# A change to a kernel

A Trainium2 kernel in raw Bass. Each change is traced through the code before it is run; then its result is given, and at the end why.

## The inputs

From the reference program:

~~~python
kernel_name = 'mk_gnn_preln_d1_gnn_r64_c80b62'
~~~

The reference program's inputs, by name, type and shape:

~~~text
x: float32 [50000, 128]
src: int32 [12500]
dst: int32 [12500]
edge_attr_3: float32 [12500, 3]
edge_attr_32: float32 [12500, 32]
edge_attr_5: float32 [12500, 5]
L0_gnn_w_rs: float32 [32, 128]
L0_gnn_w_rp: float32 [32, 128]
L0_gnn_w_rd: float32 [32, 128]
L0_gnn_w_pp: float32 [128, 256]
L0_gnn_w_pd: float32 [128, 256]
L0_gnn_res_w1: float32 [5, 128, 128]
L0_gnn_res_b1: float32 [5, 128]
L0_gnn_res_w2: float32 [5, 128, 128]
L0_gnn_res_b2: float32 [5, 128]
L0_gnn_res_wout: float32 [5, 128, 128]
~~~

## The kernel

This version passes the check below. Parts that the changes do not touch are left out, as marked.

~~~python
import concourse.bass as bass
from concourse import mybir
from contextlib import ExitStack
class Step:
    def __init__(self, i, c, unroll, total):
        if isinstance(i, int):
            i, c = 0, i * unroll + c
        self.i, self.c, self.unroll, self.total = i, c, unroll, total
        self.peeled = isinstance(i, int)
    def live(self, lag=0):
        return not self.peeled or 0 <= self.c - lag < self.total
    def has(self, lag):
        return not self.peeled or self.c - lag >= 0
    def n(self, lag=0):
        return self.i * self.unroll + (self.c - lag)
    def slot(self, lag=0):
        return (self.c - lag) % self.unroll
    def uses(self, lag=0):
# ... lines 19 to 31 left out
def load_group(eng, by_src, er, nxt, s, start, V, R, TB, done):
    def tiles(dram_rows):
        return dram_rows.rearrange("(t r) w -> r t w", r=R)
    P = er.shape[0]
    W = by_src.shape[1]
    eng.dma_start(er[V:P, s, :, 0:W], tiles(by_src[bass.ds(start + 1, TB * R), :])).then_inc(done, 16)
    eng.dma_start(er[0:V, s, :, 0:W], tiles(by_src[bass.ds(start, TB * R), :])[0].partition_broadcast(V)).then_inc(done, 16)
# ... lines 39 to 44 left out
def gnn_kernel(nc, x, src, dst, attr3, attr32, attr5, w_rs, w_rp, w_rd, w_pp, w_pd,
# ... lines 46 to 50 left out
    P = 128
    N, F = x.shape
    E = src.shape[0]
    NRBF, NP3, ND5, NMLP = attr32.shape[1], attr3.shape[1], attr5.shape[1], w1.shape[0]
    EPS = 1e-5
    TB = 4
    BLOCK = TB * P
# ... lines 58 to 68 stand in the diff
    G = -(-(-(-E // R)) // TB)
    ROWS = G * TB * R
    C_P, C_ONE, C_D, C_RBF = 0, V, 2 * V, 3 * V
    KT = C_RBF + NRBF
    W = 2 + KT
    SRC_ROWS = max(ROWS + 2, P * T + 1)
    PAD = N
    LOW = 256
    xb_view = lambda row, dram: dram[row, :].rearrange("(p t) f -> p t f", t=TB)
    ctx = ExitStack()
    with ctx:
# ... lines 80 to 83 left out
        by_low = nc.dram_tensor("edges_by_low", [P * T, W], fp32, kind="Internal").ap()
        by_src = nc.dram_tensor("edges_by_src", [SRC_ROWS, W], fp32, kind="Internal").ap()
        ysum = nc.dram_tensor("node_sums", [N + P, F], fp32, kind="Internal").ap()
        ident = sb("ident", [P, P])
        ident_h = sb("ident_h", [P, P], bf16)
        before_h = sb("before_h", [P, P], bf16)
        ones_h = sb("ones_h", [P, P], bf16)
        digits_h = sb("digits_h", [P, LOW], bf16)
        column = sb("column", [P, LOW])
        part = sb("part", [P, 1])
        trash = sb("trash", [P, 1])
        is_real = sb("is_real", [P, 1])
        neghalf = sb("neghalf", [P, TB])
        unit = sb("unit", [V, TB, KT])
        p_rows = sb("p_rows", [P, 1])
        d_rows = sb("d_rows", [P, 1])
        below = sb("below", [P, 1])
        w1_sb = sb("w1_sb", [P, NMLP, F])
        w2_sb = sb("w2_sb", [P, NMLP, F])
        wo_sb = sb("wo_sb", [P, NMLP, F])
# ... lines 104 to 108 left out
        zeros = sb("zeros", [P, 4 * F])
        psum = [ctx.enter_context(nc.psum_tensor(f"bank{i}", [P, 512], fp32)) for i in range(8)]
# ... lines 111 to 113 left out
        stats = sb("stats", [P, 4, TB, 6])
# ... lines 115 to 128 left out
        def psb(name, shape, dt=fp32):
            return own.enter_context(nc.sbuf_tensor(name, shape, dt))
        def psem(name):
            return own.enter_context(nc.semaphore(name))
        pay = psb("pay", [P, T, W])
        st_src = psb("st_src", [P, T], i32)
# ... lines 135 to 139 left out
        digit_f = psb("digit_f", [P, T])
        onehot = psb("onehot", [P, T, LOW], bf16)
        counts_h = psb("counts_h", [P, LOW], bf16)
        total = psb("total", [P, LOW])
        upto = psb("upto", [P, LOW])
        base = psb("base", [P, LOW])
        picked = psb("picked", [P, CH, LOW], bf16)
        rank_f = psb("rank_f", [P, T])
        rank_i = psb("rank_i", [P, T], i32)
# ... lines 149 to 154 stand in the diff
        rnorm = psb("rnorm", [P, 2, 4 * TB])
        nbias = psb("nbias", [P, 2, 4 * TB])
        padrow = psb("padrow", [P, 3, W])
        leadrow = psb("leadrow", [1, W])
        groups = []
        at = P * T + 1
# ... lines 161 to 167 left out
        def load_parts(dram, tile, eng, s, per):
            n = 0
            cut = FULL_P // 16 * 16
            flat = dram.rearrange("e c -> (e c)") if len(dram.shape) == 2 else dram
            for lo, hi, size in ((0, cut, T), (cut, FULL_P, T), (FULL_P, FULL_P + 1, REST)):
                if hi > lo and size:
                    first = lo * T * per
                    eng.dma_start(tile[lo:hi, 0:size * per],
                                  flat[first:first + (hi - lo) * size * per].rearrange("(p c) -> p c", p=hi - lo)).then_inc(s, 16)
                    n += 1
            return n
# ... lines 179 to 197 stand in the diff
            stored = [sem(f"n_stored{i}") for i in range(4)]
            st_done, ln_done, xc_done, nrm_v, nrm_a = (sem("n_" + s) for s in (
                "stats_done", "norm_steps_done", "centred", "rectified_by_vector", "rectified_by_scalar"))
            xT_done, s1_done, a_done, s2_done, b_done, s3_done, o_done, row_done = (sem("n_" + s) for s in (
                "xT_done", "s1_done", "a_done", "s2_done", "b_done", "s3_done", "o_done", "row_done"))
# ... lines 203 to 210 stand in the diff
            s_scan = psem("scan_steps")
            def at(b):
                return slice(N - BLOCK, N) if b == NB - 1 else slice(b * BLOCK, (b + 1) * BLOCK)
# ... lines 214 to 234 stand in the diff
                        c = ps.chunk(k, half)
                        if c is not None:
                            return ps, c, half
                return None
            with nc.Block() as block:
                @block.sync
                def _(sp):
# ... lines 242 to 248 stand in the diff
                        s = b % 4
                        sp.wait_ge(row_done, b + 1)
# ... lines 251 to 279 stand in the diff
                            sp.dma_start(wr_sb[C_RBF:KT, 1, :], w_rd).then_inc(s_w2, 16)
                            sp.dma_start(wr_sb[C_RBF:KT, 2, :], w_rs).then_inc(s_w2, 16)
                        if k == 10:
                            sp.dma_start(by_src[0:1, :], leadrow[:, :]).then_inc(s_init, 16)
                            for row, parts, each in groups:
                                sp.dma_start(by_src[row:row + parts * each, :].rearrange("(p t) w -> p t w", t=each),
                                             padrow[0:parts, 0:each, :]).then_inc(s_init, 16)
# ... lines 287 to 308 stand in the diff
                            t = c * CH + j
                            nc.gpsimd.indirect_dma_start(
                                out=ps.dram, out_offset=bass.IndirectOffsetOnAxis(ap=rank_i[:, t:t + 1], axis=0),
                                in_=pay[:, t, :], in_offset=None).then_inc(s_scat[j], 16)
                    nc.gpsimd.iota(column[:, :], [[1, LOW]], base=0, channel_multiplier=0,
                                   allow_small_or_imprecise_dtypes=True)
# ... lines 315 to 321 stand in the diff
                    nc.gpsimd.memset(st32[:, :, :], 0.0).then_inc(s_staged, 1)
                    nc.gpsimd.memset(ones_h[:, :], 1.0)
                    nc.gpsimd.memset(earlier[:, :, :], 0.0).then_inc(s_cst, 1)
                    pool.wait_ge(s_cst, 2)
# ... lines 326 to 331 left out
                    nc.gpsimd.memset(nxt[:, :, :], 0).then_inc(s_cst, 1)
                    pool.wait_ge(s_cst, 3)
                    nc.gpsimd.memset(padrow[:, :, 0:1].bitcast(i32), PAD)
                    nc.gpsimd.memset(leadrow[:, 0:1].bitcast(i32), PAD + 1).then_inc(s_cst, 1)
# ... lines 336 to 342 stand in the diff
                    nc.gpsimd.tensor_copy(pay[:, :, 2 + C_P:2 + C_P + NP3], st3[:, :, :])
                    nc.gpsimd.tensor_copy(pay[:, :, 2 + C_D:2 + C_D + ND5], st5[:, :, :])
                    nc.gpsimd.tensor_copy(pay[:, :, 2 + C_RBF:W], st32[:, :, :])
                    nc.gpsimd.memset(er[:, :, :, W:2 + P], 0.0).then_inc(s_pay, 1)
                    pool.wait_ge(s_pay, 2)
                    for c in range(CHUNKS):
                        scatter(passes[0], c)
# ... lines 350 to 356 stand in the diff
                        scatter(passes[1], c)
# ... lines 358 to 363 stand in the diff
                @block.vector
                def _(dve):
                    def stats(b, lo, hi):
                        s = b % NX
                        if lo == 0:
                            dve.wait_ge(x_in[s], 16 * (b // NX + 1))
                        for j in range(lo, hi):
                            last = nc.vector.bn_stats(stat[:, b % 16, j, :], xin[:, s, j, :])
                        if hi == TB:
                            last.then_inc(st_done, 1)
                    def ln_part(B, part):
# ... lines 375 to 382 left out
                        if part == 0:
                            dve.wait_ge(st_done, b + n)
                            V_.tensor_tensor(t[1], st[:, :, 1], st[:, :, 4], ALU.subtract).then_inc(ln_done, 1)
                            V_.tensor_tensor(t[0], st[:, :, 1], st[:, :, 4], ALU.add).then_inc(ln_done, 1)
                            V_.tensor_tensor(t[2], st[:, :, 2], st[:, :, 5], ALU.add).then_inc(ln_done, 1)
                        elif part == 1:
                            after(2)
                            V_.tensor_tensor(t[1], t[1], t[1], ALU.mult).then_inc(ln_done, 1)
                            V_.tensor_scalar(mean, t[0], 0.5, None, ALU.mult).then_inc(ln_done, 1)
                            after(4)
                            V_.scalar_tensor_tensor(out=t[1], in0=t[1], scalar=F / 4.0, in1=t[2], op0=ALU.mult, op1=ALU.add).then_inc(ln_done, 1)
                        elif part == 2:
                            after(6)
                            V_.tensor_scalar(t[2], t[1], 1.0 / F, EPS, ALU.mult, ALU.add).then_inc(ln_done, 1)
                            V_.tensor_scalar(t[3], t[1], -0.5 / F, -0.5 * EPS, ALU.mult, ALU.add).then_inc(ln_done, 1)
                            after(7)
                            V_.tensor_single_scalar(t[4].bitcast(i32), t[2].bitcast(i32), 1, op=ALU.arith_shift_right).then_inc(ln_done, 1)
                        elif part == 3:
                            after(9)
                            V_.tensor_scalar(t[5].bitcast(i32), t[4].bitcast(i32), -1.0, float(0x5f3759df), ALU.mult, ALU.add).then_inc(ln_done, 1)
                            after(10)
                            V_.tensor_tensor(t[0], t[5], t[5], ALU.mult).then_inc(ln_done, 1)
                        elif part == 4:
                            after(11)
                            V_.tensor_tensor(t[0], t[0], t[3], ALU.mult).then_inc(ln_done, 1)
                            after(12)
                            V_.scalar_tensor_tensor(out=t[5], in0=t[0], scalar=1.5, in1=t[5], op0=ALU.add, op1=ALU.mult).then_inc(ln_done, 1)
                        elif part == 5:
                            after(13)
                            V_.tensor_tensor(t[0], t[5], t[5], ALU.mult).then_inc(ln_done, 1)
                            after(14)
                            V_.tensor_tensor(t[0], t[0], t[3], ALU.mult).then_inc(ln_done, 1)
                        elif part == 6:
                            after(15)
                            V_.scalar_tensor_tensor(out=t[5], in0=t[0], scalar=1.5, in1=t[5], op0=ALU.add, op1=ALU.mult).then_inc(ln_done, 1)
                            after(16)
                            V_.tensor_tensor(t[0], t[5], t[5], ALU.mult).then_inc(ln_done, 1)
                            after(17)
                            V_.tensor_tensor(t[0], t[0], t[3], ALU.mult).then_inc(ln_done, 1)
                        elif part == 7:
                            after(18)
# ... lines 424 to 435 stand in the diff
                            if b >= 4:
                                dve.wait_ge(xT_done, b - 3)
# ... lines 438 to 447 stand in the diff
                    def digits(ps):
                        n = ps.n
                        if n == 0:
                            dve.wait_ge(s_src, 16 * N_SRC)
                            nc.vector.tensor_single_scalar(digit_i[:, :], st_src[:, :], LOW - 1, op=ALU.bitwise_and).then_inc(s_digit, 1)
                        else:
                            dve.wait_ge(s_back, 16)
                            nc.vector.tensor_single_scalar(digit_i[:, :], pay[:, :, 0].bitcast(i32), LOW.bit_length() - 1,
# ... lines 456 to 465 stand in the diff
                        nc.vector.tensor_tensor(equal[:, :, :, :], equal[:, :, :, :],
                                                earlier[:, :, :].unsqueeze(1).to_broadcast([P, CHUNKS, CH, CH]), ALU.mult).then_inc(s_digit, 1)
# ... lines 468 to 476 stand in the diff
                        dve.wait_ge(s_scan, 2 * ps.n + 1)
                        nc.vector.tensor_tensor_scan(upto[:, :], total[:, :], zeros[:, 0:LOW], 0.0, ALU.add, ALU.add).then_inc(s_scan, 1)
                        dve.wait_ge(s_scan, 2 * ps.n + 2)
                        nc.vector.tensor_tensor(base[:, :], upto[:, :], total[:, :], ALU.subtract).then_inc(s_base, 1)
                    def picks(ps, c, half):
                        n = ps.n
                        dve.wait_ge(s_run, n * CHUNKS + c + 1)
                        for j in ((0, 1, 2, 3), (4, 5, 6))[half]:
                            t = c * CH + j
# ... lines 486 to 491 stand in the diff
                            dve.wait_ge(s_corr, n + 1)
                            nc.vector.scalar_tensor_tensor(out=rank_i[:, cols], in0=rank_f[:, cols], scalar=float(n), in1=corr[:, cols],
                                                           op0=ALU.add, op1=ALU.add).then_inc(s_rank, 1)
                    n_chain = [0]
                    def link(ins):
                        n_chain[0] += 1
                        ins.then_inc(s_dve, 1)
# ... lines 499 to 559 stand in the diff
                        if b < NB and TB - by_scalar(b) <= j < TB:
                            B = batch_of(b)
                            q, i, s = B % 2, (b - batches[B][0]) * TB + j, b % NX
                            act.wait_ge(ln_done, (B + 1) * LN_OPS)
                            if b >= 4:
                                act.wait_ge(xT_done, b - 3)
                            ins = nc.scalar.activation(xn[:, b % 4, j, :], xin[:, s, j, :], ACT.Relu,
# ... lines 567 to 583 stand in the diff
                                act.wait_ge(s_w, 16 * 5)
# ... lines 585 to 591 stand in the diff
                                act.wait_ge(o_done, k - 4)
                            nc.scalar.activation(s3[:, (k - 2) % 3, :], BANK_X[(k - 2) % 4][:, :], ACT.Silu,
                                                 bias=b2_sb[:, m:m + 1]).then_inc(s3_done, 1)
                        if 0 <= k - 3 < NB:
# ... lines 596 to 599 left out
                            nc.scalar.copy(rowout[:, b % 4, :, :].rearrange("p t f -> p (t f)"), BANK_O[:, :]).then_inc(row_done, 1)
                @block.tensor
# ... lines 602 to 612 stand in the diff
                        nc.tensor.matmul(BANK_COUNT[:, 0:LOW], ones_h[:, :], counts_h[:, :], start=True, **start).then_inc(s_total, 1)
                        nc.tensor.matmul(BANK_RUN[:, 0:LOW], before_h[:, :], counts_h[:, :], start=True, **start)
                    def running(ps, c):
                        pe.wait_ge(s_pick, (ps.n * CHUNKS + c) * CH)
                        for t in range((c - 1) * CH, c * CH):
                            last = nc.tensor.matmul(BANK_RUN[:, 0:LOW], ident_h[:, :], onehot[:, t, :], start=False, **start)
                        last.then_inc(s_run, 1)
# ... lines 620 to 626 stand in the diff
                            for j in range(TB):
                                last = nc.tensor.matmul(BANK_X[k % 4][:, j * P:(j + 1) * P], xn[:, k % 4, j, :], ident[:, :],
                                                        start=j == 0, stop=False, is_transpose=True, skip_group_check=True)
                            last.then_inc(xT_done, 1)
                        for ps in passes:
                            if k == ps.chunks:
                                pe.wait_ge(s_base, ps.n + 1)
                                nc.tensor.matmul(BANK_RUN[:, 0:LOW], ident[:, :], base[:, :], start=False, **start).then_inc(s_run, 1)
                            elif ps.chunk(k):
                                running(ps, ps.chunk(k))
                        if 0 <= k - 1 < NB:
                            pe.wait_ge(s1_done, k)
                            if k == 1:
                                pe.wait_ge(s_w, 16 * 5)
                            if k >= 2:
                                pe.wait_ge(s2_done, k - 1)
# ... lines 643 to 651 stand in the diff
                        if 0 <= k - 2 < NB:
                            pe.wait_ge(s2_done, k - 1)
                            nc.tensor.matmul(BANK_X[(k - 2) % 4][:, :], w2_sb[:, m, :], s2[:, (k - 2) % 3, :], start=False, stop=True,
                                             skip_group_check=True).then_inc(b_done, 1)
                        if 0 <= k - 3 < NB:
# ... lines 657 to 673 left out
        def final_stage():
# ... lines 675 to 679 left out
            with ExitStack() as own:
# ... lines 681 to 690 left out
                with nc.Block() as block:
                    @block.sync
                    def _(sp):
                        def load_x(k, lag):
                            if k.live(lag):
                                s = k.slot(lag)
                                if k.has(lag + 4):
                                    sp.wait_ge(row_done, k.n(lag + 3))
                                    alone(sp, passed)
                                sp.dma_start(xin[:, s, :, :], xb_view(rows_of(k)(lag), x)).then_inc(x_in[s], 16)
# ... lines 701 to 716 left out
                    def _(dve):
                        def body(k):
                            if k.live(3):
# ... lines 720 to 724 left out
                                nc.vector.tensor_tensor(rowout[:, q, :, :].rearrange("p t f -> p (t f)"), BANK_O[:, :],
                                                        xin[:, q, :, :].rearrange("p t f -> p (t f)"), ALU.add).then_inc(row_done, 1)
                        steps(dve, body)
                    @block.scalar
                    def _(act):
                        def silu1(k):
                            if k.live():
# ... lines 732 to 735 left out
                                nc.scalar.activation(s1[:, s, :], BANK_X[s][:, :], ACT.Silu).then_inc(s1_done, 1)
                        def silu2(k):
                            if k.live(1):
# ... lines 739 to 742 left out
                                nc.scalar.activation(s2[:, s, :], BANK_A[:, :], ACT.Silu, bias=b1_sb[:, m:m + 1]).then_inc(s2_done, 1)
                        def silu3(k):
                            if k.live(2):
# ... lines 746 to 749 left out
                                nc.scalar.activation(s3[:, s, :], BANK_X[s][:, :], ACT.Silu, bias=b2_sb[:, m:m + 1]).then_inc(s3_done, 1)
# ... lines 751 to 766 left out
                    def _(pe):
                        def body(k):
# ... lines 769 to 777 left out
                            if k.live(1):
# ... lines 779 to 782 left out
                                nc.tensor.matmul(BANK_A[:, :], w1_sb[:, m, :], s1[:, s, :], start=True, stop=True).then_inc(a_done, 1)
# ... lines 784 to 802 left out
def edge_phase(nc, env):
# ... lines 804 to 806 left out
    P, F, TB, V, R, G, KT, W, BLOCK, EPS = (env[n] for n in ("P", "F", "TB", "V", "R", "G", "KT", "W", "BLOCK", "EPS"))
    x, by_src, ysum, psum, sb = (env[n] for n in ("x", "by_src", "ysum", "psum", "sb"))
    ident, unit, trash, is_real, neghalf, zeros = (
        env[n] for n in ("ident", "unit", "trash", "is_real", "neghalf", "zeros"))
    w1_sb, w2_sb, wo_sb, b1_sb, b2_sb, wr_sb, wpp_sb, wpd_sb = (
# ... lines 812 to 814 left out
    xg, xn, stats, mv, ve, rstd, s1, s2, s3, urow = (
# ... lines 816 to 819 left out
    C_P, C_RBF, p_rows, d_rows = (env[n] for n in ("C_P", "C_RBF", "p_rows", "d_rows"))
# ... lines 821 to 839 left out
    with ExitStack() as own:
# ... lines 841 to 855 left out
        def nm(k, lag, m, plus=0):
# ... lines 857 to 863 left out
        with nc.Block() as block:
# ... lines 865 to 884 left out
            def _(pool):
                def carry_rows(k, lag):
# ... lines 887 to 891 left out
                    nc.gpsimd.tensor_copy(er[0:V, s, :, 2:W], unit[:, :, :]).then_inc(unit_done, 1)
# ... lines 893 to 901 left out
                def scale(k, lag):
                    if k.live(lag):
# ... lines 904 to 906 left out
                        nc.gpsimd.tensor_scalar(ve[:, s, :], mv[:, s, :, 1], EPS, None, ALU.add).then_inc(ve_done, 1)
                        pool.wait_ge(ve_done, k.n(lag - 1))
                        nc.gpsimd.tensor_tensor(rstd[:, s, :], ve[:, s, :], neghalf[:, :], ALU.pow).then_inc(rstd_done, 1)
                def add_row(k, j):
                    if previous(k, j):
# ... lines 912 to 916 left out
                        nc.gpsimd.indirect_dma_start(
                            out=ysum, out_offset=bass.IndirectOffsetOnAxis(ap=row_i[:, s, b:b + 1], axis=0),
                            in_=urow[:, b, 0, :], in_offset=None, compute_op=ALU.add).then_inc(added[b], 16)
                def all_sums(k, j):
                    if k.live(1):
# ... lines 922 to 925 left out
                        nc.gpsimd.tensor_tensor(allsum[:, j % 2, 0, :], prod[:, j % 2, 0, :], prod[:, j % 2, 1, :], ALU.add).then_inc(sum1_done, 1)
                        pool.wait_ge(sum1_done, nt(k, j, 1))
                        pool.wait_ge(ms_done, nt(k, j, 1))
                        nc.gpsimd.tensor_tensor(allsum[:, j % 2, 1, :], allsum[:, j % 2, 0, :], msg[:, s, j, :], ALU.add).then_inc(sum_done, 1)
# ... lines 930 to 949 left out
            def _(dve):
                def indices(k, lag):
# ... lines 952 to 963 left out
                    nc.vector.tensor_scalar(row_f[:, s, :], srcf[:, s, :], trash[:, 0:1], is_real[:, 0:1], ALU.subtract, ALU.mult).then_inc(idx_a, 1)
                    dve.wait_ge(idx_a, n)
                    nc.vector.tensor_tensor(nxtf[:, s, :], row_f[:, s, :], ends[:, s, :], ALU.mult).then_inc(idx_b, 1)
                    dve.wait_ge(idx_b, n)
                    nc.vector.tensor_scalar(row_i[:, s, :], nxtf[:, s, :], trash[:, 0:1], None, ALU.add).then_inc(row_done, 1)
# ... lines 969 to 990 left out
                def residual(k, m):
                    if k.live():
# ... lines 993 to 995 left out
                        nc.vector.scalar_tensor_tensor(out=h2[:, m, :], in0=BANK_B[:, :], scalar=b2_sb[:, MLP[m]:MLP[m] + 1],
                                                       in1=hT[:, k.slot(), :], op0=ALU.add, op1=ALU.add).then_inc(h2_done, 1)
# ... lines 998 to 1039 left out
                def rectify(k, lag):
                    if k.live(lag):
                        dve.wait_ge(xT_done, k.n(lag - 1))
                        if k.has(lag + U):
                            dve.wait_ge(s1_done, k.n(lag + U - 1))
                        nc.vector.tensor_scalar_max(hT[:, k.slot(lag), :], HT_AT_G[:, :], 0.0).then_inc(hT_done, 1)
# ... lines 1046 to 1299 left out
~~~

## The check

Each version is built for the chip and then run in the instruction-level simulator with its race detector on. The run must end, and the outputs must be finite and agree with the reference within bounds. A version can fail by a data race, a semaphore race, a deadlock, NaN or inf, wrong values, a read of memory that it has not written, or a refusal by the build. The simulator fills memory that was never written with NaN and refuses most reads of bytes that still belong to an earlier tile. The race detector takes semaphore waits and drains, with what follows from them, as order. Queue order serves between TensorE's matmuls and transposes, except in the row-tile case below; on another engine it does not order a compute instruction's write after an earlier compute instruction's read, whatever the distance. It also counts as data races, when nothing orders them, two engines on one PSUM bank and 32-partition quadrant, reads included; two matmuls from different row tiles of one tiling mode into one bank and quadrant; and two Pool instructions in which different Q7 cores both read or both write the same 16 partitions, the cores being counted from each operand's start partition. A wait on an engine's compute instruction covers its earlier compute instructions. Most reads of SBUF or PSUM bytes last written under another tensor's name are refused, padding included.

## Change 1, to the kernel above

~~~diff
--- before.py
+++ after.py
@@ -58,11 +58,12 @@
     NB = -(-N // BLOCK)
     NX = 14
     CH = 7
+    OH = 14
     T = -(-E // P)
     CHUNKS = T // CH
     assert CHUNKS * CH == T
     FULL_P = E // T
-    assert T <= 256 and T < 9 * 11
+    assert T <= 256 and T % OH == 0
     REST = E - FULL_P * T
     V = 5
     R = P - V
@@ -149,6 +150,7 @@
         equal = psb("equal", [P, CHUNKS, CH, CH])
         earlier = psb("earlier", [P, CH, CH])
         corr = psb("corr", [P, T])
+        warm = psb("warm", [P, 1])
         stat = psb("stat", [P, 16, TB, 6])
         lnt = psb("lnt", [P, 2, 6, 4 * TB])
         means = psb("means", [P, 2, 4 * TB])
@@ -179,19 +181,21 @@
         N_SRC = 3
         N_REST = 12
         class Pass:
-            def __init__(self, n, digits, bases, chunks, dram):
-                self.n, self.digits, self.onehots, self.bases, self.chunks, self.dram = n, digits, digits + 1, bases, chunks, dram
+            def __init__(self, n, onehots, bases, chunks, dram):
+                self.n, self.onehots, self.bases, self.chunks, self.dram = n, onehots, bases, chunks, dram
             def made(self, k):
                 g = k - self.onehots
-                return range(9 * g, min(9 * g + 9, T)) if g >= 0 else range(0)
+                return range(OH * g, OH * (g + 1)) if 0 <= g < T // OH else range(0)
             def chunk(self, k, lag=0):
-                c = k - lag - self.chunks
-                return c // 2 if c >= 0 and c % 2 == 0 and c // 2 < CHUNKS else None
+                for c in range(CHUNKS):
+                    if self.chunks + 5 * c // 2 + lag == k:
+                        return c
+                return None
         def first_stage():
             m = 0
             BANK_X = (psum[0], psum[1], psum[2], psum[6])
             BANK_A, BANK_COUNT, BANK_RUN, BANK_O = psum[3], psum[4], psum[5], psum[7]
-            passes = (Pass(0, 5, 18, 20, by_low), Pass(1, 53, 66, 68, by_src))
+            passes = (Pass(0, 0, 8, 10, by_low), Pass(1, 50, 58, 60, by_src))
             LN_OPS = 20
             batches = [(0, 2), (2, 2)] + [(b, min(4, NB - b)) for b in range(4, NB, 4)]
             x_in = [sem(f"n_x_in{i}") for i in range(NX)]
@@ -203,8 +207,8 @@
             s_w, s_w2, s_cst, s_staged, s_src, s_edges, s_pay, s_init, s_back, s_dve = (psem(s) for s in (
                 "weights_in", "edge_weights_in", "constants_made", "stages_cleared", "src_in", "edges_in",
                 "payload_made", "tables_initialised", "sorted_by_low_in", "constants_derived"))
-            s_dig, s_corr, oh_v, oh_p, s_count, s_counts, s_total, s_base, s_run, s_pick, s_rank = (psem(s) for s in (
-                "digits_made", "corrections_made", "onehots_by_vector", "onehots_by_pool", "counts_done", "counts_read", "totals_done",
+            s_dig, s_corr, s_oh, s_count, s_counts, s_total, s_base, s_run, s_pick, s_rank = (psem(s) for s in (
+                "digits_made", "corrections_made", "onehots_made", "counts_done", "counts_read", "totals_done",
                 "bases_made", "running_counts", "ranks_picked", "rank_indices_made"))
             s_scat = [psem(f"scattered{i}") for i in range(CH)]
             s_digit = psem("digit_steps")
@@ -214,21 +218,24 @@
             def batch_of(b):
                 return next(i for i, (s, n) in enumerate(batches) if s <= b < s + n)
             def stats_at(k):
-                blocks = (2 * k + 4, 2 * k + 5) if 0 <= k < 6 else (k + 10,)
+                blocks = (2 * k + 2, 2 * k + 3) if k < 5 else (k + 7,)
                 return [b for b in blocks if b < NB]
             def parts_at(k):
-                if k == 1:
+                if k == 0:
+                    return [(1, p) for p in range(8)]
+                if k == 2:
                     return [(2, p) for p in range(8)]
-                if k in (4, 5):
-                    return [(3, p) for p in range(4 * (k - 4), 4 * (k - 3))]
                 todo = []
-                for B in range(4, len(batches)):
-                    p = k - (batches[B][0] - 6)
-                    if 0 <= p < 4:
-                        todo += [(B, 2 * p), (B, 2 * p + 1)]
+                for B in range(3, len(batches)):
+                    p = k - (batches[B][0] - 3)
+                    if p in (0, 1):
+                        todo += [(B, 4 * p + i) for i in range(4)]
                 return todo
             def by_scalar(b):
-                return 2
+                k = b - 1
+                return TB if any(ps.onehots <= k <= ps.onehots + T // OH for ps in passes) else TB // 2
+            def by_vector(n):
+                return sum(by_scalar(b) < TB for b in range(n))
             def picks_at(k):
                 for ps in passes:
                     for half in (0, 1):
@@ -242,7 +249,8 @@
                     def load_x(b):
                         s = b % NX
                         if b >= NX:
-                            sp.wait_ge(nrm_v, b - NX + 1)
+                            if by_vector(b - NX + 1):
+                                sp.wait_ge(nrm_v, by_vector(b - NX + 1))
                             sp.wait_ge(nrm_a, b - NX + 1)
                         sp.dma_start(xin[:, s, :, :], xb_view(at(b), x)).then_inc(x_in[s], 16)
                     def store(b):
@@ -251,29 +259,34 @@
                         if b == NB - 1:
                             sp.wait_ge(stored[(b - 1) % 4], 16 * ((b - 1) // 4 + 1))
                         sp.dma_start(xb_view(at(b), ysum), rowout[:, s, :, :]).then_inc(stored[s], 16)
-                    for b in range(2):
-                        load_x(b)
-                    sp.dma_start(w1_sb[:, :, :], w1.rearrange("m k n -> k m n")).then_inc(s_w, 16)
+                    load_x(0)
+                    load_x(1)
+                    sp.wait_ge(s_staged, 1)
+                    assert load_parts(src, st_src[:, :], sp, s_src, 1) == N_SRC
+                    sp.dma_start(w1_sb[:, m, :], w1[m, :, :]).then_inc(s_w, 16)
                     with nc.allow_non_contiguous_dma(reason="biases to partitions"):
                         sp.dma_start(b1_sb[:, :], b1.rearrange("m k -> k m"), allow_slow_non_contiguous=True).then_inc(s_w, 16)
                         sp.dma_start(b2_sb[:, :], b2.rearrange("m k -> k m"), allow_slow_non_contiguous=True).then_inc(s_w, 16)
-                    sp.dma_start(w2_sb[:, :, :], w2.rearrange("m k n -> k m n")).then_inc(s_w, 16)
-                    sp.dma_start(wo_sb[:, :, :], wout.rearrange("m k n -> k m n")).then_inc(s_w, 16)
-                    for b in range(2, 6):
+                    load_x(2)
+                    load_x(3)
+                    sp.dma_start(w2_sb[:, m, :], w2[m, :, :]).then_inc(s_w, 16)
+                    sp.dma_start(wo_sb[:, m, :], wout[m, :, :]).then_inc(s_w, 16)
+                    for b in range(4, 8):
                         load_x(b)
-                    sp.wait_ge(s_staged, 1)
-                    n_src = load_parts(src, st_src[:, :], sp, s_src, 1)
-                    assert n_src == N_SRC
+                    sp.wait_ge(s_staged, 2)
                     n_rest = 0
                     for dram, tile, per in ((dst, st_dst, 1), (attr3, st3, NP3), (attr5, st5, ND5), (attr32, st32, NRBF)):
                         flat = tile[:, :] if per == 1 else tile[:, :, :].rearrange("p t c -> p (t c)")
                         n_rest += load_parts(dram, flat, sp, s_edges, per)
                     assert n_rest == N_REST
-                    for b in range(6, NX):
+                    for b in range(8, NX):
                         load_x(b)
-                    for k in range(NB + 4):
+                    for k in range(2, NB + 4):
                         if k == 6:
                             sp.wait_ge(s_cst, 4)
+                            sp.dma_start(w1_sb[:, m + 1:, :], w1[m + 1:, :, :].rearrange("m k n -> k m n")).then_inc(s_w2, 16)
+                            sp.dma_start(w2_sb[:, m + 1:, :], w2[m + 1:, :, :].rearrange("m k n -> k m n")).then_inc(s_w2, 16)
+                            sp.dma_start(wo_sb[:, m + 1:, :], wout[m + 1:, :, :].rearrange("m k n -> k m n")).then_inc(s_w2, 16)
                             sp.dma_start(wpp_sb[:, :], w_pp).then_inc(s_w2, 16)
                             sp.dma_start(wpd_sb[:, :], w_pd).then_inc(s_w2, 16)
                             sp.dma_start(wr_sb[C_RBF:KT, 0, :], w_rp).then_inc(s_w2, 16)
@@ -287,22 +300,16 @@
                             sp.dma_start(ysum[N:N + P, :], zeros[:, 0:F]).then_inc(s_init, 16)
                         if 0 <= k - 4 < NB:
                             store(k - 4)
-                        if NX <= k + 11 < NB:
-                            load_x(k + 11)
+                        if NX <= k + 12 < NB:
+                            load_x(k + 12)
                     for s in s_scat:
                         sp.wait_ge(s, 2 * 16 * CHUNKS)
                     sp.wait_ge(s_init, 16 * (2 + len(groups)))
                     with nc.allow_non_contiguous_dma(reason="one word of each row"):
                         load_group(sp, by_src, er, nxt, 0, 0, V, R, TB, rows_in[0])
-                    sp.wait_ge(s_w2, 16 * 5)
+                    sp.wait_ge(s_w2, 16 * 8)
                 @block.gpsimd
                 def _(pool):
-                    def onehots(ps):
-                        pool.wait_ge(s_dig, ps.n + 1)
-                        for k in range(ps.onehots, ps.onehots + 11):
-                            for t in list(ps.made(k))[3:]:
-                                last = nc.gpsimd.tensor_scalar(onehot[:, t, :], digits_h[:, :], digit_f[:, t:t + 1], None, ALU.is_equal)
-                            last.then_inc(oh_p, 1)
                     def scatter(ps, c):
                         pool.wait_ge(s_rank, ps.n * CHUNKS + c + 1)
                         for j in range(CH):
@@ -315,7 +322,7 @@
                     nc.gpsimd.iota(part[:, :], [[0, 1]], base=0, channel_multiplier=1,
                                    allow_small_or_imprecise_dtypes=True)
                     nc.gpsimd.memset(zeros[:, :], 0.0).then_inc(s_cst, 1)
-                    nc.gpsimd.memset(st_src[:, :], PAD)
+                    nc.gpsimd.memset(st_src[:, :], PAD).then_inc(s_staged, 1)
                     nc.gpsimd.memset(st_dst[:, :], 0)
                     nc.gpsimd.memset(st3[:, :, :], 0.0)
                     nc.gpsimd.memset(st5[:, :, :], 0.0)
@@ -336,7 +343,6 @@
                     nc.gpsimd.memset(pay[:, :, 2:2 + C_RBF], 0.0).then_inc(s_pay, 1)
                     pool.wait_ge(s_pay, 1)
                     nc.gpsimd.memset(pay[:, :, 2 + C_ONE:3 + C_ONE], 1.0)
-                    onehots(passes[0])
                     pool.wait_ge(s_edges, 16 * N_REST)
                     nc.gpsimd.tensor_copy(pay[:, :, 0:1].bitcast(i32), st_src[:, :].unsqueeze(2))
                     nc.gpsimd.tensor_copy(pay[:, :, 1:2].bitcast(i32), st_dst[:, :].unsqueeze(2))
@@ -350,7 +356,6 @@
                     for s in s_scat:
                         pool.wait_ge(s, 16 * CHUNKS)
                     nc.gpsimd.dma_start(pay[:, :, :], by_low.rearrange("(p t) w -> p t w", t=T)).then_inc(s_back, 16)
-                    onehots(passes[1])
                     pool.wait_ge(s_back, 16)
                     pool.wait_ge(s_init, 16 * (2 + len(groups)))
                     for c in range(CHUNKS):
@@ -358,6 +363,7 @@
                     for s in s_scat:
                         pool.wait_ge(s, 2 * 16 * CHUNKS)
                     pool.wait_ge(rows_in[0], 48)
+                    pool.wait_ge(s_dve, 4)
                     nc.gpsimd.tensor_copy(er[0:V, 0, :, 2:W], unit[:, :, :]).then_inc(unit_done, 1)
                     for j in range(TB):
                         gather_tile(nc.gpsimd, x, yin, er, 0, j, gathered[0])
@@ -424,12 +430,13 @@
                             if B >= 2:
                                 last = batches[B - 2][0] + batches[B - 2][1]
                                 dve.wait_ge(nrm_a, last)
-                                dve.wait_ge(nrm_v, last)
+                                if by_vector(last):
+                                    dve.wait_ge(nrm_v, by_vector(last))
                             V_.scalar_tensor_tensor(out=r, in0=t[0], scalar=1.5, in1=t[5], op0=ALU.add, op1=ALU.mult).then_inc(ln_done, 1)
                             after(19)
                             V_.scalar_tensor_tensor(out=nb, in0=mean, scalar=-1.0, in1=r, op0=ALU.mult, op1=ALU.mult).then_inc(ln_done, 1)
                     def centre(b):
-                        if b < NB:
+                        if b < NB and by_scalar(b) < TB:
                             B = batch_of(b)
                             q, i, s, d = B % 2, (b - batches[B][0]) * TB, b % NX, TB - by_scalar(b)
                             dve.wait_ge(ln_done, (B + 1) * LN_OPS)
@@ -438,10 +445,10 @@
                             nc.vector.tensor_tensor(xn[:, b % 4, 0:d, :], xin[:, s, 0:d, :],
                                                     means[:, q, i:i + d].unsqueeze(2).to_broadcast([P, d, F]), ALU.subtract).then_inc(xc_done, 1)
                     def rectify(b):
-                        if b < NB:
+                        if b < NB and by_scalar(b) < TB:
                             B = batch_of(b)
                             q, i, d = B % 2, (b - batches[B][0]) * TB, TB - by_scalar(b)
-                            dve.wait_ge(xc_done, b + 1)
+                            dve.wait_ge(xc_done, by_vector(b + 1))
                             nc.vector.scalar_tensor_tensor(out=xn[:, b % 4, 0:d, :], in0=xn[:, b % 4, 0:d, :], scalar=0.0,
                                                            in1=rnorm[:, q, i:i + d].unsqueeze(2).to_broadcast([P, d, F]),
                                                            op0=ALU.max, op1=ALU.mult).then_inc(nrm_v, 1)
@@ -456,10 +463,10 @@
                                                            op=ALU.arith_shift_right).then_inc(s_digit, 1)
                         dve.wait_ge(s_digit, 3 * n + 1)
                         nc.vector.tensor_copy(digit_f[:, :], digit_i[:, :]).then_inc(s_dig, 1)
+                        dve.wait_ge(s_dig, n + 1)
                     def corrections(ps):
                         n = ps.n
                         d = digit_f[:, :].rearrange("p (c j) -> p c j", j=CH)
-                        dve.wait_ge(s_dig, n + 1)
                         nc.vector.tensor_tensor(equal[:, :, :, :], d.unsqueeze(3).to_broadcast([P, CHUNKS, CH, CH]),
                                                 d.unsqueeze(2).to_broadcast([P, CHUNKS, CH, CH]), ALU.is_equal).then_inc(s_digit, 1)
                         dve.wait_ge(s_digit, 3 * n + 2)
@@ -468,9 +475,9 @@
                         dve.wait_ge(s_digit, 3 * n + 3)
                         nc.vector.tensor_reduce(corr[:, :], equal[:, :, :, :].rearrange("p c j i -> p (c j) i"), AX.X, ALU.add).then_inc(s_corr, 1)
                     def onehots(ps, k):
-                        for t in list(ps.made(k))[:3]:
+                        for t in ps.made(k):
                             last = nc.vector.tensor_scalar(onehot[:, t, :], digits_h[:, :], digit_f[:, t:t + 1], None, ALU.is_equal)
-                        last.then_inc(oh_v, 1)
+                        last.then_inc(s_oh, 1)
                     def totals(ps):
                         dve.wait_ge(s_total, ps.n + 1)
                         nc.vector.tensor_copy(total[:, :], BANK_COUNT[:, 0:LOW]).then_inc(s_scan, 1)
@@ -486,6 +493,8 @@
                             nc.vector.scalar_tensor_tensor(
                                 out=picked[:, j, :], in0=BANK_RUN[:, 0:LOW], scalar=1.0, in1=onehot[:, t, :],
                                 op0=ALU.mult, op1=ALU.mult, accum_out=rank_f[:, t:t + 1]).then_inc(s_pick, 1)
+                    def ranks(ps, c, half):
+                        n = ps.n
                         if half == 1:
                             cols = slice(c * CH, (c + 1) * CH)
                             dve.wait_ge(s_pick, (n * CHUNKS + c + 1) * CH)
@@ -499,61 +508,59 @@
                         dve.wait_ge(s_dve, n_chain[0])
                     dve.wait_ge(s_cst, 1)
                     link(nc.vector.tensor_scalar(ident[:, :], column[:, 0:P], part[:, 0:1], None, ALU.is_equal))
+                    nc.vector.tensor_copy(digits_h[:, :], column[:, :])
+                    nc.vector.tensor_scalar(ident_h[:, :], column[:, 0:P], part[:, 0:1], None, ALU.is_equal)
+                    nc.vector.tensor_scalar(before_h[:, :], column[:, 0:P], part[:, 0:1], None, ALU.is_gt).then_inc(s_dve, 1)
                     for b in (0, 1):
                         stats(b, 0, TB)
                     for part_ in range(8):
                         ln_part(0, part_)
-                    for b in (0, 1):
-                        centre(b)
-                        rectify(b)
-                    for b in (2, 3):
-                        stats(b, 0, TB)
-                    for part_ in range(8):
-                        ln_part(1, part_)
-                    nc.vector.tensor_copy(digits_h[:, :], column[:, :])
-                    nc.vector.tensor_scalar(ident_h[:, :], column[:, 0:P], part[:, 0:1], None, ALU.is_equal)
-                    nc.vector.tensor_scalar(before_h[:, :], column[:, 0:P], part[:, 0:1], None, ALU.is_gt)
-                    nc.vector.tensor_scalar(trash[:, :], part[:, :], float(N), None, ALU.add)
-                    nc.vector.tensor_scalar(is_real[:, :], part[:, :], float(V), None, ALU.is_ge)
-                    nc.vector.tensor_scalar(p_rows[:, :], part[:, :], float(C_P + V), None, ALU.is_lt)
-                    nc.vector.tensor_scalar(below[:, :], part[:, :], float(C_D + V), None, ALU.is_lt)
-                    link(nc.vector.memset(unit[:, :, :], 0.0))
-                    nc.vector.tensor_scalar(d_rows[:, :], part[:, :], float(C_D), below[:, 0:1], ALU.is_ge, ALU.mult)
-                    for t in range(TB):
-                        nc.vector.memset(unit[:, t, C_ONE:C_ONE + 1], 1.0)
-                        nc.vector.tensor_copy(unit[:, t, C_P:C_P + NP3], ident[0:V, 0:NP3])
-                        last = nc.vector.tensor_copy(unit[:, t, C_D:C_D + ND5], ident[0:V, 0:ND5])
-                    last.then_inc(s_dve, 1)
+                    digits(passes[0])
                     for k in range(NB):
                         blocks, todo = stats_at(k), parts_at(k)
-                        early = len(blocks) == 2
-                        centre(k + 2)
-                        if not early:
-                            for B, p in todo[:1]:
-                                ln_part(B, p)
+                        centre(k + 1)
                         for b in blocks[:1]:
-                            stats(b, 0, 2)
-                        rectify(k + 2)
-                        for b in blocks[:1]:
-                            stats(b, 2, TB)
+                            stats(b, 0, TB)
+                        rectify(k + 1)
                         for b in blocks[1:]:
                             stats(b, 0, TB)
-                        for B, p in todo if early else todo[1:]:
+                        for B, p in todo[:1]:
+                            ln_part(B, p)
+                        pick = picks_at(k)
+                        if pick:
+                            picks(*pick)
+                        for B, p in todo[1:2]:
                             ln_part(B, p)
                         for ps in passes:
-                            if k == ps.digits:
+                            if k == ps.onehots and ps.n:
                                 digits(ps)
                             if len(ps.made(k)):
                                 onehots(ps, k)
-                            if k == ps.onehots + 11:
+                            if k == ps.onehots + T // OH:
                                 corrections(ps)
                             if k == ps.bases:
                                 dve.wait_ge(s_count, ps.n + 1)
                                 nc.vector.tensor_copy(counts_h[:, :], BANK_COUNT[:, 0:LOW]).then_inc(s_counts, 1)
                             if k == ps.bases + 1:
                                 totals(ps)
-                        if picks_at(k):
-                            picks(*picks_at(k))
+                        for B, p in todo[2:]:
+                            ln_part(B, p)
+                        if pick:
+                            ranks(*pick)
+                        if k == 9:
+                            nc.vector.tensor_scalar(trash[:, :], part[:, :], float(N), None, ALU.add)
+                            nc.vector.tensor_scalar(is_real[:, :], part[:, :], float(V), None, ALU.is_ge)
+                            nc.vector.tensor_scalar(p_rows[:, :], part[:, :], float(C_P + V), None, ALU.is_lt)
+                            nc.vector.tensor_scalar(below[:, :], part[:, :], float(C_D + V), None, ALU.is_lt)
+                            nc.vector.memset(unit[:, :, :], 0.0).then_inc(s_dve, 1)
+                        if k == 11:
+                            dve.wait_ge(s_dve, 3)
+                            nc.vector.tensor_scalar(d_rows[:, :], part[:, :], float(C_D), below[:, 0:1], ALU.is_ge, ALU.mult)
+                            for t in range(TB):
+                                nc.vector.memset(unit[:, t, C_ONE:C_ONE + 1], 1.0)
+                                nc.vector.tensor_copy(unit[:, t, C_P:C_P + NP3], ident[0:V, 0:NP3])
+                                last = nc.vector.tensor_copy(unit[:, t, C_D:C_D + ND5], ident[0:V, 0:ND5])
+                            last.then_inc(s_dve, 1)
                 @block.scalar
                 def _(act):
                     def norm(b, j):
@@ -567,17 +574,19 @@
                                                        bias=nbias[:, q, i:i + 1], scale=rnorm[:, q, i:i + 1])
                             if j == TB - 1:
                                 ins.then_inc(nrm_a, 1)
-                    for b in (0, 1):
-                        for j in range(TB):
-                            norm(b, j)
+                    act.wait_ge(s_cst, 1)
+                    nc.scalar.activation(warm[:, :], zeros[:, 0:1], ACT.Silu)
+                    for j in range(TB):
+                        norm(0, j)
                     for k in range(NB + 3):
                         if k < NB:
                             act.wait_ge(xT_done, k + 1)
                             if k >= 3:
                                 act.wait_ge(a_done, k - 2)
                             nc.scalar.activation(s1[:, k % 3, :], BANK_X[k % 4][:, :], ACT.Silu).then_inc(s1_done, 1)
-                        norm(k + 2, 1)
-                        norm(k + 2, 2)
+                        norm(k + 1, 0)
+                        norm(k + 1, 1)
+                        norm(k + 1, 2)
                         if 0 <= k - 1 < NB:
                             act.wait_ge(a_done, k)
                             if k == 1:
@@ -585,7 +594,7 @@
                             if k >= 4:
                                 act.wait_ge(b_done, k - 3)
                             nc.scalar.activation(s2[:, (k - 1) % 3, :], BANK_A[:, :], ACT.Silu, bias=b1_sb[:, m:m + 1]).then_inc(s2_done, 1)
-                        norm(k + 2, 3)
+                        norm(k + 1, 3)
                         if 0 <= k - 2 < NB:
                             act.wait_ge(b_done, k - 1)
                             if k >= 5:
@@ -602,11 +611,10 @@
                 def _(pe):
                     start = dict(stop=True, skip_group_check=True)
                     def counts(ps, g):
-                        pe.wait_ge(oh_v, ps.n * 11 + g + 1)
-                        pe.wait_ge(oh_p, ps.n * 11 + g + 1)
+                        pe.wait_ge(s_oh, ps.n * (T // OH) + g + 1)
                         for t in ps.made(ps.onehots + g):
                             last = nc.tensor.matmul(BANK_COUNT[:, 0:LOW], ident_h[:, :], onehot[:, t, :], start=t == 0, **start)
-                        if g == 10:
+                        if g == T // OH - 1:
                             last.then_inc(s_count, 1)
                     def seeds(ps):
                         pe.wait_ge(s_counts, ps.n + 1)
@@ -620,7 +628,8 @@
                     pe.wait_ge(s_dve, 1)
                     for k in range(NB + 3):
                         if k < NB:
-                            pe.wait_ge(nrm_v, k + 1)
+                            if by_scalar(k) < TB:
+                                pe.wait_ge(nrm_v, by_vector(k + 1))
                             pe.wait_ge(nrm_a, k + 1)
                             if k >= 4:
                                 pe.wait_ge(s3_done, k - 3)
@@ -643,9 +652,9 @@
                             nc.tensor.matmul(BANK_A[:, :], w1_sb[:, m, :], s1[:, (k - 1) % 3, :], start=True, stop=True).then_inc(a_done, 1)
                         for ps in passes:
                             g = k - 1 - ps.onehots
-                            if 0 <= g < 11:
+                            if 0 <= g < T // OH:
                                 if ps.n == 0 and g == 0:
-                                    pe.wait_ge(s_dve, 3)
+                                    pe.wait_ge(s_dve, 2)
                                 counts(ps, g)
                             if k == ps.bases:
                                 seeds(ps)
~~~

### Trace

1. The diff in order.
 - Header: `OH = 14`, and the assert becomes `T % OH == 0`. New SBUF `warm` [P,1].
 - `Pass`: loses `digits`; new `made`, `chunk` and constants (0, 8, 10) and (50, 58, 60).
 - Semaphores: `oh_v` and `oh_p` become `s_oh`.
 - Schedule: `stats_at` and `parts_at` change, `by_scalar` moves tiles of blocks between engines, and the new `by_vector` counts the blocks that DVE shares.
 - SP: load order, weights split between `s_w` and `s_w2`, `s_staged` in two counts, `load_x(k + 12)`.
 - Pool: one-hots removed, a second `s_staged` increment, a wait on `s_dve` 4.
 - DVE: `nrm_v`/`xc_done` counted by `by_vector`, all one-hots here, `ranks` split from `picks`, setup moved to k = 9 and 11, preamble `centre`/`rectify` removed, loop calls `centre(k + 1)` and `rectify(k + 1)`.
 - ACT: warm-up, `norm(0, j)`, `norm(k + 1, j)`.
 - PE: `s_oh`, 7 groups, conditional `nrm_v` wait.

2. T. The old Pool loop took `list(ps.made(k))[3:]` for 11 groups of 9, with T < 99 and T a multiple of 7. For every group to have its Pool share, T must exceed 93, so T = 98 and `CHUNKS` = 14. Then 98 % 14 = 0 and T // OH = 7. The assert holds; `made` covers 0..97 in 7 trips.

3. `chunk`. `5 * c // 2` gives 0, 2, 5, 7, ..., 32. Do half 0 and half 1 collide? Half 0 sits at offsets 0, 2, 5, 7 and half 1 at 1, 3, 6, 8, so each k has at most one pick. Pass 0 runs from k = 10 to 43; pass 1 from 60 to 93. The old plan reached 68 + 26 + 1 = 95, so NB is large enough. On PE, chunk 0 is falsy in `elif ps.chunk(k)` but is taken by `k == ps.chunks`. This closes.

4. Statistics against the norm steps. `stats_at`: k=0 gives 2, 3; k=1 gives 4, 5; k=2 gives 6, 7; k=4 gives 10, 11; k=5 gives 12; then k + 7. `parts_at`: batch 1 (2, 3) at k=0, batch 2 (4..7) at k=2, batch 3 (8..11) at k=5 and 6, batch 4 (12..15) at 9 and 10. Each batch's last stats precede its parts in DVE order, and `st_done` is waited for in part 0. Coefficients for block b0 are ready at k = b0 - 2, before the `centre(b0)` of k = b0 - 1. This closes as to order.

5. Staging and weights. `memset(st_src)` raises `s_staged` to 1 before the src DMA, and `memset(st32)` raises it to 2 before the other loads. `s_w` still gets five DMAs (w1, b1, b2, w2, wo), matching `16 * 5`. `s_w2` gets 3 + 5 = 8, matching `16 * 8`. The first stage uses only slice m = 0, which is under `s_w`. This closes.

6. Who normalises each block? The split is `by_scalar(b)` with `k = b - 1` and the test `ps.onehots <= k <= ps.onehots + T // OH`.
 - Blocks 1..8 (k = 0..7): TB = 4, all by ACT.
 - Block 9 (k = 8): 2.
 - Blocks 51..58 (k = 50..57): 4.
 - Block 0: k = -1. `0 <= -1` is false and `50 <= -1` is false, so it returns `TB // 2` = 2.

 Block 0 is therefore shared: two tiles for ACT, two for DVE.

7. ACT on block 0. `for j in range(TB): norm(0, j)` meets `TB - by_scalar(b) <= j < TB`, that is 2 <= j < 4. Tiles 2 and 3 are written to `xn[:, 0, ...]`, and j = 3 raises `nrm_a` to 1. Tiles 0 and 1 are skipped on ACT.

8. DVE on block 0. Is there a call `centre(0)` or `rectify(0)`? The preamble `for b in (0, 1): centre(b); rectify(b)` is deleted. The new preamble does stats of 0 and 1, `ln_part(0, ...)` and `digits(passes[0])`. The loop then calls `centre(k + 1)` and `rectify(k + 1)` from k = 0, so the lowest block is 1. Nothing writes tiles 0 and 1 of block 0, and no `nrm_v` increment belongs to it.

9. PE at k = 0. `if by_scalar(k) < TB` is 2 < 4, true, so PE executes `pe.wait_ge(nrm_v, by_vector(k + 1))` with `by_vector(1)` = 1. The only increment of `nrm_v` is at the end of `rectify`. Blocks 1..8 fail `by_scalar(b) < TB`, so the first call that could issue it is `rectify(9)` at DVE iteration k = 8. PE sits before its first transpose, and `xT_done` stays 0.

10. Can DVE reach k = 8 and release PE? At k = 0 it does stats 2 and 3, batch 1 and the first one-hots, none waiting on PE. At k = 1 it does stats and one-hots. At k = 2, `parts_at(2)` runs all of batch 2; part 7 has B = 2, `last` = 0 + 2 = 2, and waits `nrm_a` >= 2. `nrm_a` is 1. The second count comes from `norm(1, 3)` in ACT's iteration k = 0, which comes after `act.wait_ge(xT_done, k + 1)` = 1. That is PE's blocked transpose. So DVE waits on ACT, ACT on PE, PE on DVE: a cycle.

11. Would it clear without that wait? Even at k = 8, `rectify(9)` waits `xc_done` >= `by_vector(10)`, which counts blocks 0 and 9 = 2, while only `centre(9)` has incremented. DVE would stop there as well, so no schedule frees `nrm_v`. SP also stops: at k = 2, `load_x(14)` asks `by_vector(1)` = 1 of `nrm_v`.

12. Remaining places. Does a fault come sooner than the stall? `digits_h`, written on DVE, is read by the one-hots on DVE: `digits` ends with `dve.wait_ge(s_dig, n + 1)`, which covers the earlier instructions. `warm` reads `zeros` after `s_cst` 1, raised by the memset of `zeros`. `ident_h` and `before_h` carry `s_dve` 2, which PE would wait for before `counts`. The k = 9 and 11 setup raises `s_dve` to 3 and 4, matching Pool's wait. `onehot` is rewritten in pass 1 from k = 50, after the picks at 43 had waited for the last `s_run` of pass 0. None of these fails.

13. Weighing. The missing DVE half of block 0 is certain on every schedule: `nrm_v` never reaches 1, PE never issues its first block, and ACT, DVE, SP and Pool pile up behind it. The unwritten tiles of `xn` are never read because PE does not pass the wait. The Trainium skill describes an unsatisfiable set of semaphore waits as a usual cause of a kernel hang, and this is one. The forecast is a deadlock.

Verdict before the run: it deadlocks (chance of passing: 3 in 100).

### Result

The version deadlocked.

~~~text
DeadlockException: Deadlock detected!
simulate(): machine quiescent with 14 timeline(s) still parked — deadlock:
  Core 0: PE waits for DVE, DVE waits for ACT, ACT waits for PE.
  The program has branches, so an instruction said to be still to come may never run.
  Core 0: PE is stuck at I-5563 (EventSemaphore, just before kernel.py:637): n_rectified_by_vector (Sem128) is 0 and must be >= 1. DVE I-1595 (TensorScalarPtr, kernel.py:452) would add 1, but comes 117 instructio
~~~

## Trying a fix

Steps 6 to 9 found it: PE waits for `n_rectified_by_vector` >= 1 at 0, since block 0 is shared yet DVE starts at block 1. Assigning block 0 wholly to ACT keeps the plan. Likewise unmet: with `oh_p` gone, DVE reads `earlier` without any wait on Pool; `s_cst` 3 supplies it.

~~~diff
--- before.py
+++ after.py
@@ -233,5 +233,5 @@
                 return todo
             def by_scalar(b):
-                k = b - 1
+                k = max(b - 1, 0)
                 return TB if any(ps.onehots <= k <= ps.onehots + T // OH for ps in passes) else TB // 2
             def by_vector(n):
@@ -468,4 +468,5 @@
                         n = ps.n
                         d = digit_f[:, :].rearrange("p (c j) -> p c j", j=CH)
+                        dve.wait_ge(s_cst, 3)
                         nc.vector.tensor_tensor(equal[:, :, :, :], d.unsqueeze(3).to_broadcast([P, CHUNKS, CH, CH]),
                                                 d.unsqueeze(2).to_broadcast([P, CHUNKS, CH, CH]), ALU.is_equal).then_inc(s_digit, 1)
~~~

`by_scalar(0)` becomes 4 and `by_vector(1)` 0, so `norm(0, j)` fills all tiles, PE needs only `nrm_a`, and `rectify(9)` needs `xc_done` 1. The `s_cst` wait depends on Pool setup likely free of DVE waits; through `s_counts` it also orders PE's read of `ones_h`. The remaining risk is another race hidden by the stall, or left-out Pool lines that write `earlier` after `s_cst` 3. Chance of passing: 82 in 100.

The patched version passed the check.

The run confirms that both hunks together remove the deadlock and bring no reported race; it was not on a chip. The `max` cures the stall and gives up DVE's half of block 0. The `s_cst` hunk was not run alone and rests on a guess at left-out Pool lines. "without any wait on Pool" is false: `dve.wait_ge(s_cst, 1)` stands in the preamble, but Pool raises that count before it clears `earlier`.

## Why change 1 failed

The deciding rule comes from the code: every count awaited needs an issuer that does not depend on the waiter passing that same wait. Before the change the preamble's `centre(b)` and `rectify(b)` supplied that issuer for block 0. A chip would hang too; the Trainium skill, on debugging hangs, names unsatisfiable semaphore waits as a cause.

For `earlier` the rule is that a read on one engine of what another wrote needs a wait that covers the write. Pool's one-hots came after that write, and PE's wait for `oh_p`, then DVE's for `xT_done`, carried the order to `corrections`.

The trace in hindsight. The forecast of a deadlock was right. Step 11 misplaces the later stop: without the wait of batch 2, DVE would halt at k = 6, where part 7 of batch 3 needs `nrm_a` >= 4, and `centre(9)`, which waits for `xT_done` >= 6, would never increment `xc_done`. Its conclusion, that nothing frees `nrm_v`, still holds. Steps 6 to 10 decided it.

Step 12 passed over `earlier`, which Pool writes and `corrections` reads. Before the change that read came at k = 17, after stats of block 27, whose load SP issued beyond `sp.wait_ge(s_cst, 4)`. Now it comes at k = 7 after stats of block 14, loaded at SP's k = 2, ahead of that wait; `s_staged` is raised before the memset of `earlier`. A race there is likely, but no run showed it; the patched version has the wait.

To carry over. When a rule that splits work between engines is rewritten and a preamble is dropped, evaluate the rule at the first block and match each awaited count to a call. When a step moves earlier, look for the waits it relied on further along.
